# A change to a kernel

A Trainium2 kernel in Tile for eight cores. Each change is traced through the code before it is run; then its result is given, and at the end why.

## The inputs

From the reference program:

~~~python
kernel_name = 'mk_seq_preln_d1_jaxref_r8_4159b4'
~~~

The reference program's inputs, by name, type and shape, before any split over the cores:

~~~text
L0_attn_x: bfloat16 [8, 256, 256]
L0_attn_log_decay: bfloat16 [16]
L0_attn_Wq: bfloat16 [256, 256]
L0_attn_Wk: bfloat16 [256, 256]
L0_attn_Wv: bfloat16 [256, 256]
L0_attn_Wo: bfloat16 [256, 256]
L0_attn_Wg1: bfloat16 [256, 16]
L0_attn_Wg2: bfloat16 [16, 256]
L0_attn_norm_w: bfloat16 [256]
L0_ffn_router_w: bfloat16 [256, 8]
L0_ffn_gate_w: bfloat16 [8, 256, 512]
L0_ffn_up_w: bfloat16 [8, 256, 512]
L0_ffn_down_w: bfloat16 [8, 512, 256]
~~~

## The kernel

This version passes the check below.

~~~python
import concourse.bass as bass
from concourse import mybir
BF = mybir.dt.bfloat16
F32 = mybir.dt.float32
F16 = mybir.dt.float16
I32 = mybir.dt.int32
AF = mybir.ActivationFunctionType
ALU = mybir.AluOpType
AX = mybir.AxisListType
EPS = 1e-5
BIG = 16384.0
GROUP = [list(range(8))]
def input_shard_spec():
    return {"L0_attn_x": (("core_a", "core_b", "hbm"), None, None)}
def kernel(tc, ins, outs):
    nc = tc.nc
    V, S, G, T = nc.vector, nc.scalar, nc.gpsimd, nc.tensor
    out = outs[0]
    i = {k[3:]: v for k, v in ins.items()}
    with tc.sbuf_pool(name="sb", bufs=1) as sb, tc.psum_pool(name="ps", bufs=8) as pp, tc.manual_schedule():
        def st(shape, dt, name):
            return sb.tile(shape, dt, name=name)
        def pt(dt=F32):
            return pp.tile([128, 512 if dt == F32 else 1024], dt, name="ps", tag="ps")
        x = st([128, 2, 256], BF, "x")
        nc.sync.dma_start(out=x[:], in_=i["attn_x"][0].rearrange("(a p) d -> p a d", p=128))
        ldb = st([128, 16], BF, "ldb")
        nc.scalar.dma_start(out=ldb[:], in_=i["attn_log_decay"][:][None, :].broadcast_to([128, 16]))
        def wload(eng, name, cols):
            t = st([128, 2, cols], BF, "w_" + name)
            eng.dma_start(out=t[:], in_=i[name].rearrange("(k p) e -> p k e", p=128))
            return t
        wq = wload(nc.sync, "attn_Wq", 256)
        wk = wload(nc.sync, "attn_Wk", 256)
        wv = st([128, 2, 272], BF, "wv")
        nc.sync.dma_start(out=wv[:, :, 0:256], in_=i["attn_Wv"].rearrange("(k p) e -> p k e", p=128))
        nc.sync.dma_start(out=wv[:, :, 256:272], in_=i["attn_Wg1"].rearrange("(k p) e -> p k e", p=128))
        wg2 = st([16, 256], BF, "wg2")
        nc.sync.dma_start(out=wg2[:], in_=i["attn_Wg2"][:, :])
        wo = wload(nc.sync, "attn_Wo", 256)
        rw = wload(nc.sync, "ffn_router_w", 8)
        nw16 = st([128, 2], BF, "nw16")
        nc.sync.dma_start(out=nw16[:], in_=i["attn_norm_w"].rearrange("(a p) -> p a", a=2))
        gw = st([128, 8, 2, 512], BF, "gw")
        uw = st([128, 8, 2, 512], BF, "uw")
        dw = st([128, 8, 4, 256], BF, "dw")
        for e in range(8):
            nc.sync.dma_start(out=gw[:, e], in_=i["ffn_gate_w"][e].rearrange("(k p) f -> p k f", p=128))
            nc.sync.dma_start(out=uw[:, e], in_=i["ffn_up_w"][e].rearrange("(k p) f -> p k f", p=128))
            nc.sync.dma_start(out=dw[:, e], in_=i["ffn_down_w"][e].rearrange("(k p) f -> p k f", p=128))
        small = dict(allow_small_or_imprecise_dtypes=True)
        onesb = st([128, 512], BF, "onesb")
        V.memset(onesb[:], 1.0)
        scr = st([128, 2], F32, "scr")
        V.memset(scr[:], 0.0)
        def table(func):
            S.activation(scr[:, 1:2], scr[:, 0:1], func)
        def warm(n, cols=512):
            p = pt()
            for _ in range(n):
                T.matmul(p[:, 0:cols], lhsT=onesb[:, 0:128], rhs=onesb[:, 0:cols], start=True, stop=True)
        table(AF.Exp)
        warm(3)
        onesf = st([128, 128], F32, "onesf")
        V.memset(onesf[:], 1.0)
        meanw = st([128, 128], BF, "meanw")
        V.memset(meanw[:], 1.0 / 256.0)
        blk = st([128, 8, 16], F32, "blk")
        V.memset(blk[:], 1.0)
        mhalf = st([128, 2], F32, "mhalf")
        V.memset(mhalf[:], -0.5)
        epst = st([128, 2], F32, "epst")
        V.memset(epst[:, 0:1], EPS)
        V.memset(epst[:, 1:2], EPS * 306.25)
        idb = st([128, 128], BF, "idb")
        G.affine_select(out=idb[:], in_=onesb[:, 0:128], pattern=[[-1, 128]], compare_op=ALU.is_equal, fill=0.0, base=0, channel_multiplier=1)
        dif = st([128, 32], F32, "dif")
        G.iota(dif[:], pattern=[[4, 32]], base=0, channel_multiplier=-1, **small)
        V.tensor_scalar(dif[:], dif[:], -3.0, None, ALU.max)
        c03 = st([128, 4], F32, "c03")
        G.iota(c03[:], pattern=[[1, 4]], base=0, channel_multiplier=0, **small)
        c41 = st([128, 32], F32, "c41")
        G.iota(c41[:], pattern=[[4, 32]], base=1, channel_multiplier=0, **small)
        for c, b in ((1, 0), (-1, 15)):
            G.affine_select(out=blk[:], in_=blk[:], pattern=[[-16 * c, 8], [0, 16]], compare_op=ALU.is_ge, fill=0.0, base=b, channel_multiplier=c)
        idf = st([128, 128], F32, "idf")
        G.affine_select(out=idf[:], in_=onesf[:], pattern=[[-1, 128]], compare_op=ALU.is_equal, fill=0.0, base=0, channel_multiplier=1)
        vz = st([128, 2, 2, 8, 32], F32, "vz")
        V.memset(vz[:].rearrange("p a b c d -> p (a b c d)"), 0.0)
        xt = st([128, 2, 256], BF, "xt")
        pxt = pt(BF)
        for k in range(2):
            for t in range(2):
                T.transpose(pxt[:, 256 * k + 128 * t : 256 * k + 128 * t + 128], x[:, t, 128 * k : 128 * k + 128], idb[:])
        S.copy(xt[:].rearrange("p a b -> p (a b)"), pxt[:, 0:512])
        def ln_var(srcs, nm):
            mv = st([128, 2, 2], F32, "mv" + nm)
            bs = [st([128, 6], F32, f"bs{nm}{t}") for t in range(2)]
            for t in range(2):
                V.bn_stats(bs[t][:], srcs[t])
            for t in range(2):
                V.bn_aggr(mv[:, t], bs[t][:])
            return mv
        mv1 = ln_var([x[:, 0], x[:, 1]], "1")
        rstd = st([128, 2], F32, "rstd")
        V.tensor_scalar(rstd[:], mv1[:, :, 1], EPS, None, ALU.add)
        ee = st([128, 648], F32, "ee")
        dpa = ee[:, 0:512].rearrange("p (a b) -> p a b", a=16)
        dqa = ee[:, 512:576].rearrange("p (a b) -> p a b", a=16)
        qa = ee[:, 576:640].rearrange("p (a b) -> p a b", a=2)
        qb = ee[:, 640:648].rearrange("p (a b) -> p a b", a=2)
        def outer(eng, dst, l, r):
            n, m = dst.shape[1], dst.shape[2]
            eng.tensor_tensor(dst, l.unsqueeze(2).broadcast_to([128, n, m]), r.unsqueeze(1).broadcast_to([128, n, m]), ALU.mult)
        ldm = st([128, 2, 8], F32, "ldm")
        ldc = st([128, 2], F32, "ldc")
        outer(G, dpa[:, 0:8], ldb[:, 0:8], dif[:])
        G.tensor_tensor(ldm[:], ldb[:].rearrange("p (a b) -> p a b", a=2), blk[:, :, 0].unsqueeze(1).broadcast_to([128, 2, 8]), ALU.mult)
        outer(G, dqa, ldb[:], c03[:])
        G.tensor_tensor(rstd[:], rstd[:], mhalf[:], ALU.pow)
        S.activation(ee[:, 0:256], ee[:, 0:256], AF.Exp)
        outer(V, dpa[:, 8:16], ldb[:, 8:16], dif[:])
        V.tensor_reduce(ldc[:], ldm[:], AX.X, ALU.add)
        outer(V, qa, ldc[:], c41[:])
        outer(V, qb, ldc[:], c03[:])
        S.activation(ee[:, 256:648], ee[:, 256:648], AF.Exp)
        warm(1)
        pmean = pt()
        for k in range(2):
            T.matmul(pmean[:, 0:256], lhsT=meanw[:], rhs=xt[:, k, :], start=(k == 0), stop=(k == 1))
        xc = st([128, 2, 256], F32, "xc")
        xhi = st([128, 2, 256], BF, "xhi")
        xlo = st([128, 2, 256], BF, "xlo")
        for k in range(2):
            V.tensor_tensor(xc[:, k], xt[:, k], pmean[:, 0:256], ALU.subtract)
            S.copy(xhi[:, k], xc[:, k])
        for k in range(2):
            V.tensor_tensor(xlo[:, k], xc[:, k], xhi[:, k], ALU.subtract)
        table(AF.Silu)
        warm(2)
        pR = pt()
        rb = st([128, 256], F32, "rb")
        for t in range(2):
            T.matmul(pR[:, 128 * t : 128 * t + 128], lhsT=rstd[:, t : t + 1].broadcast_to([128, 128]), rhs=idf[:], start=True, stop=True)
        V.tensor_copy(rb[:], pR[:, 0:256])
        par = st([128, 2], F32, "par")
        V.tensor_reduce(par[:, 0:1], blk[:, 0::2, 0:1].rearrange("p a b -> p (a b)"), AX.X, ALU.add)
        V.tensor_reduce(par[:, 1:2], blk[:, 1::2, 0:1].rearrange("p a b -> p (a b)"), AX.X, ALU.add)
        pq = [pt(), pt()]
        pk = [pt(), pt()]
        def proj_qk(h):
            n = 0
            for k in range(2):
                for xx in (xhi, xlo):
                    for dst, w in ((pq[h], wq), (pk[h], wk)):
                        T.matmul(dst[:, 0:256], lhsT=w[:, k, 128 * h : 128 * h + 128], rhs=xx[:, k, :], start=(n == 0), stop=(n == 3))
                    n += 1
        def proj_tok(dst, w, t):
            n = 0
            for k in range(2):
                for xx in (xhi, xlo):
                    T.matmul(dst, lhsT=xx[:, k, 128 * t : 128 * t + 128], rhs=w[:, k, :], start=(n == 0), stop=(n == 3))
                    n += 1
        proj_qk(0)
        proj_qk(1)
        qT = st([128, 2, 256], F32, "qT")
        ks = st([128, 2, 256], F32, "ks")
        kTm = [st([128, 2, 256], F32, f"kT{j}") for j in range(2)]
        def scale_qk(h):
            V.tensor_tensor(qT[:, h], pq[h][:, 0:256], rb[:], ALU.mult)
            V.tensor_tensor(ks[:, h], pk[h][:, 0:256], rb[:], ALU.mult)
        def silu_qk(h):
            S.activation(qT[:, h], qT[:, h], AF.Silu)
            for j in range(2):
                S.activation(kTm[j][:, h], ks[:, h], AF.Silu, scale=par[:, j : j + 1])
        dm = st([128, 16, 128], F32, "dm")
        def dm_mul(eng, g):
            eng.tensor_tensor(
                dm[:, 2 * g : 2 * g + 2].rearrange("p h (a b) -> p h a b", b=4),
                dpa[:, 2 * g : 2 * g + 2].unsqueeze(3).broadcast_to([128, 2, 32, 4]),
                dqa[:, 2 * g : 2 * g + 2].unsqueeze(2).broadcast_to([128, 2, 32, 4]),
                ALU.mult,
            )
        def dm_sel(g):
            G.affine_select(out=dm[:, 2 * g : 2 * g + 2], in_=dm[:, 2 * g : 2 * g + 2], pattern=[[0, 2], [1, 128]], compare_op=ALU.is_ge, fill=0.0, base=0, channel_multiplier=-1)
        for g in range(4):
            dm_mul(G, g)
            dm_sel(g)
        scale_qk(0)
        silu_qk(0)
        scale_qk(1)
        silu_qk(1)
        for g in range(4, 8):
            dm_mul(V, g)
            dm_sel(g)
        pv = [pt(), pt()]
        proj_tok(pv[0][:, 0:272], wv, 0)
        scd = st([128, 16, 2, 128], F32, "scd")
        sc = {}
        def scores(h):
            sc[h] = [pt() for _ in range(4)]
            for j in range(2):
                for t in range(2):
                    for g in range(4):
                        T.matmul(
                            sc[h][g][:, 256 * j + 128 * t : 256 * j + 128 * t + 128],
                            lhsT=kTm[j][32 * g : 32 * g + 32, h, 128 * t : 128 * t + 128],
                            rhs=qT[32 * g : 32 * g + 32, h, 128 * t : 128 * t + 128],
                            start=True, stop=True, tile_position=(32 * g, 0),
                        )
        def decay(h, g, how):
            hd = 8 * h + 2 * g
            dmb = dm[:, hd : hd + 2].unsqueeze(2).broadcast_to([128, 2, 2, 128])
            s4 = sc[h][g][:].rearrange("p (j a b) -> p j a b", j=2, a=2)
            if how == "copy":
                S.copy(scd[:, hd : hd + 2], s4)
            elif how == "pool":
                G.tensor_tensor(scd[:, hd : hd + 2], scd[:, hd : hd + 2], dmb, ALU.mult)
            else:
                V.tensor_tensor(scd[:, hd : hd + 2], s4, dmb, ALU.mult)
        scores(0)
        decay(0, 3, "copy")
        decay(0, 3, "pool")
        proj_tok(pv[1][:, 0:272], wv, 1)
        pkt = pt()
        proj_tok(pkt[:, 0:256], wk, 0)
        decay(0, 0, "dve")
        g1 = st([128, 2, 16], F32, "g1")
        ktok = st([128, 16, 16], F32, "ktok")
        ktz = st([128, 2, 8, 32], F32, "ktz")
        G.memset(ktz[:].rearrange("p a b c -> p (a b c)"), 0.0)
        for t in range(2):
            vv = pv[t][:, 0:256].rearrange("p (a j c) -> p j a c", a=8, j=2)
            for j in range(2):
                S.activation(vz[:, t, j, :, 16 * j : 16 * j + 16], vv[:, j], AF.Silu, scale=rstd[:, t : t + 1])
            S.activation(g1[:, t], pv[t][:, 256:272], AF.Copy, scale=rstd[:, t : t + 1])
            if t == 0:
                S.activation(ktok[:], pkt[:, 0:256].rearrange("p (a b) -> p a b", a=16), AF.Silu, scale=rstd[:, 0:1])
        decay(0, 1, "dve")
        decay(0, 2, "dve")
        scores(1)
        for j in range(2):
            G.tensor_tensor(ktz[:, j, :, 16 * j : 16 * j + 16], ktok[:, j::2, :], dm[:, j::2, 127:128].broadcast_to([128, 8, 16]), ALU.mult)
        decay(1, 0, "dve")
        decay(1, 1, "dve")
        qd = st([128, 2, 128], F32, "qd")
        V.tensor_tensor(
            qd[:].rearrange("p h (a b) -> p h a b", b=4), qa.unsqueeze(3).broadcast_to([128, 2, 32, 4]), qb.unsqueeze(2).broadcast_to([128, 2, 32, 4]), ALU.mult
        )
        qdT = st([128, 2, 128], F32, "qdT")
        V.tensor_tensor(qdT[:], qT[:, :, 128:256], qd[:], ALU.mult)
        decay(1, 3, "copy")
        decay(1, 3, "pool")
        decay(1, 2, "dve")
        smk = st([128, 2, 128], F32, "smk")
        wg2f = st([16, 256], F32, "wg2f")
        og = st([128, 2, 256], F32, "og")
        sq = st([128, 2, 256], F32, "sq")
        on = st([128, 2, 256], F32, "on")
        rr = st([128, 2, 16], F32, "rr")
        rre = st([128, 2, 16, 16], F32, "rre")
        po = {}
        def o_T(h, *tt):
            if 0 in tt:
                po[h] = pt()
            for t in tt:
                if t == 1:
                    for g in range(4):
                        gs = slice(32 * g, 32 * g + 32)
                        T.matmul(po[h][gs, 128:256], lhsT=smk[gs, h, gs], rhs=qdT[gs, h], start=True, stop=False, tile_position=(32 * g, 32 * g), skip_group_check=True)
                for j in range(2):
                    for g in range(4):
                        T.matmul(
                            po[h][32 * g : 32 * g + 32, 128 * t : 128 * t + 128],
                            lhsT=vz[:, t, j, 4 * h + g, :],
                            rhs=scd[:, 8 * h + 2 * g + j, t],
                            start=(t == 0 and j == 0), stop=(j == 1), tile_position=(0, 32 * g), skip_group_check=True,
                        )
        def gate_o(h):
            V.scalar_tensor_tensor(og[:, h], th[:, h], 1.0, po[h][:, 0:256], ALU.add, ALU.mult)
            S.activation(sq[:, h], og[:, h], AF.Square)
        def rms(h):
            pms = pt()
            for t in range(2):
                T.matmul(pms[:, 8 * t : 8 * t + 8], lhsT=sq[:, h, 128 * t : 128 * t + 128], rhs=blks[:], start=True, stop=True)
            V.tensor_scalar(rr[:, h], pms[:, 0:16], EPS, None, ALU.add)
            V.reciprocal(rr[:, h], rr[:, h])
            S.activation(rre[:, h], rr[:, h].unsqueeze(2).broadcast_to([128, 16, 16]), AF.Sqrt)
        def norm_o(h):
            prb = pt()
            for t in range(2):
                T.transpose(prb[:, 128 * t : 128 * t + 128], rre[:, h, 8 * t : 8 * t + 8].rearrange("p a b -> p (a b)"), idf[:])
            V.scalar_tensor_tensor(on[:, h], og[:, h], nwh[:, h : h + 1], prb[:, 0:256], ALU.mult, ALU.mult)
        def project(t, h):
            ts = slice(128 * t, 128 * t + 128)
            T.matmul(px[t][:, 0:264], lhsT=on[:, h, ts], rhs=ro[:, h, :], start=False, stop=(h == 1))
        rx = st([128, 2, 272], BF, "rx")
        G.memset(rx[:, 0, 128:256], 0.0)
        G.memset(rx[:, 1, 0:128], 0.0)
        G.tensor_copy(rx[:, 0, 0:128], idb[:])
        G.tensor_copy(rx[:, 1, 128:256], idb[:])
        ro = st([128, 2, 264], F32, "ro")
        G.tensor_copy(ro[:, :, 0:256], wo[:])
        pr = pt()
        for k in range(2):
            T.matmul(pr[:, 0:8], lhsT=onesb[:, 0:128], rhs=rw[:, k, :], start=(k == 0), stop=(k == 1))
        pw = pt(BF)
        woT = st([128, 2, 256], BF, "woT")
        for e in range(2):
            for d in range(2):
                T.transpose(pw[:, 256 * e + 128 * d : 256 * e + 128 * d + 128], wo[:, d, 128 * e : 128 * e + 128], idb[:])
        S.copy(woT[:].rearrange("p a b -> p (a b)"), pw[:, 0:512])
        rcf = st([128, 2, 8], F32, "rcf")
        rm = st([128, 8], F32, "rm")
        V.tensor_scalar(rm[:], pr[:, 0:8], 1.0 / 256.0, None, ALU.mult)
        V.tensor_tensor(rcf[:], rw[:], rm[:].unsqueeze(1).broadcast_to([128, 2, 8]), ALU.subtract)
        V.tensor_copy(rx[:, :, 256:264], rcf[:])
        V.tensor_tensor(rx[:, :, 264:272], rcf[:], rx[:, :, 256:264], ALU.subtract)
        blks = st([128, 8], F32, "blks")
        V.tensor_scalar(blks[:], blk[:, :, 0], 1.0 / 64.0, None, ALU.mult)
        nwh = st([128, 2], F32, "nwh")
        V.tensor_scalar(nwh[:], nw16[:], 0.5, None, ALU.mult)
        S.copy(wg2f[:], wg2[:])
        pg1 = pt()
        g1T = st([16, 256], F32, "g1T")
        for t in range(2):
            T.transpose(pg1[0:16, 128 * t : 128 * t + 128], g1[:, t], idf[:])
        S.copy(g1T[:], pg1[0:16, 0:256])
        o_T(0, 0)
        pkv = pt()
        for h in range(2):
            for j in range(2):
                T.matmul(pkv[:, 128 * h : 128 * h + 128], lhsT=ktz[:, j, 4 * h : 4 * h + 4, :].rearrange("p a b -> p (a b)"), rhs=vz[:, 0, j, 4 * h : 4 * h + 4, :].rearrange("p a b -> p (a b)"), start=(j == 0), stop=(j == 1))
        S.copy(smk[:].rearrange("p a b -> p (a b)"), pkv[:, 0:256])
        pg = pt()
        th = st([128, 2, 256], F32, "th")
        for h in range(2):
            T.matmul(pg[:, 256 * h : 256 * h + 256], lhsT=wg2f[:, 128 * h : 128 * h + 128], rhs=g1T[:], start=True, stop=True)
            S.activation(th[:, h], pg[:, 256 * h : 256 * h + 256], AF.Tanh, scale=0.5)
        table(AF.Sqrt)
        o_T(0, 1)
        gate_o(0)
        w8 = st([128, 8], F32, "w8")
        G.iota(w8[:], pattern=[[-1, 8]], base=8, channel_multiplier=0, **small)
        ut = st([128, 128], BF, "ut")
        G.affine_select(out=ut[:], in_=onesb[:, 0:128], pattern=[[1, 128]], compare_op=ALU.is_gt, fill=0.0, base=0, channel_multiplier=-1)
        eb = st([128, 8], BF, "eb")
        G.iota(eb[:], pattern=[[256, 8]], base=0, channel_multiplier=0, **small)
        G.affine_select(out=eb[:], in_=eb[:], pattern=[[0, 8]], compare_op=ALU.is_equal, fill=0.0, base=0, channel_multiplier=1)
        iov = st([128, 8, 64], F16, "iov")
        G.iota(iov[:], pattern=[[256, 8], [1, 64]], base=0, channel_multiplier=0, **small)
        thr = st([128, 8, 3], F32, "thr")
        G.iota(thr[:], pattern=[[0, 8], [64, 3]], base=64, channel_multiplier=0, **small)
        ovv = st([128, 8, 3], F32, "ovv")
        G.iota(ovv[:], pattern=[[256, 8], [64, 3]], base=64 - int(BIG), channel_multiplier=0, **small)
        ove = st([128, 8, 3], F32, "ove")
        G.iota(ove[:], pattern=[[1, 8], [0, 3]], base=0, channel_multiplier=0, **small)
        one24 = st([128, 24], F32, "one24")
        G.memset(one24[:], 1.0)
        rms(0)
        pwr = pt()
        for d in range(2):
            n = 0
            for e in range(2):
                for j in range(2):
                    T.matmul(pwr[:, 8 * d : 8 * d + 8], lhsT=woT[:, e, 128 * d : 128 * d + 128], rhs=rx[:, e, 256 + 8 * j : 264 + 8 * j], start=(n == 0), stop=(n == 3))
                    n += 1
        V.tensor_copy(ro[:, :, 256:264], pwr[:, 0:16].rearrange("p (d e) -> p d e", d=2))
        o_T(1, 0, 1)
        gate_o(1)
        norm_o(0)
        px = [pt(), pt()]
        for t in range(2):
            ts = slice(128 * t, 128 * t + 128)
            for k in range(2):
                T.matmul(px[t][:, 0:264], lhsT=xt[:, k, ts], rhs=rx[:, k, 0:264], start=(k == 0), stop=False)
                T.matmul(px[t][:, 256:264], lhsT=xt[:, k, ts], rhs=rx[:, k, 264:272], start=False, stop=(k == 1), skip_group_check=True)
        rms(1)
        for t in range(2):
            project(t, 0)
        warm(3, 256)
        norm_o(1)
        warm(3, 256)
        for t in range(2):
            project(t, 1)
        mxz = st([128, 2], F32, "mxz")
        for t in range(2):
            V.tensor_reduce(mxz[:, t : t + 1], px[t][:, 256:264], AX.X, ALU.max)
        mv2 = ln_var([px[0][:, 0:256], px[1][:, 0:256]], "2")
        sd = st([128, 2], F32, "sd")
        sd17 = st([128, 2], F32, "sd17")
        S.activation(sd17[:], mv2[:, :, 1], AF.Sqrt, scale=306.25, bias=epst[:, 1:2])
        S.activation(sd[:], mv2[:, :, 1], AF.Sqrt, bias=epst[:, 0:1])
        warm(7, 256)
        mc = st([128, 2], F32, "mc")
        V.tensor_tensor(mc[:], mxz[:], sd17[:], ALU.min)
        t8 = st([128, 2, 8], F32, "t8")
        wm = st([128, 2], F32, "wm")
        oh = st([128, 2, 8], BF, "oh")
        for t in range(2):
            V.scalar_tensor_tensor(t8[:, t], px[t][:, 256:264], mc[:, t : t + 1], w8[:], ALU.is_ge, ALU.mult)
        rstd2 = st([128, 2], F32, "rstd2")
        V.reciprocal(rstd2[:], sd[:])
        V.tensor_reduce(wm[:], t8[:], AX.X, ALU.max)
        nb2 = st([128, 2], F32, "nb2")
        V.scalar_tensor_tensor(nb2[:], mv2[:, :, 0], -1.0, rstd2[:], ALU.mult, ALU.mult)
        for t in range(2):
            V.tensor_scalar(oh[:, t], w8[:], wm[:, t : t + 1], None, ALU.is_equal)
        hb = st([128, 2, 256], BF, "hb")
        x1 = st([128, 2, 256], F32, "x1")
        for t in range(2):
            S.activation(hb[:, t], px[t][:, 0:256], AF.Identity, scale=rstd2[:, t : t + 1], bias=nb2[:, t : t + 1])
        pc = pt()
        for t in range(2):
            c = pc[:, 8 * t : 8 * t + 8]
            T.matmul(c, lhsT=onesb[:, 0:128], rhs=eb[:], start=True, stop=False)
            if t == 1:
                T.matmul(c, lhsT=onesb[:, 0:128], rhs=oh[:, 0], start=False, stop=False)
            T.matmul(c, lhsT=ut[:], rhs=oh[:, t], start=False, stop=True)
        for t in range(2):
            T.matmul(pc[:, 16:24], lhsT=onesb[:, 0:128], rhs=oh[:, t], start=(t == 0), stop=(t == 1))
        warm(4, 256)
        sl = st([128, 2], F32, "sl")
        tr = st([128, 2, 8], F32, "tr")
        for t in range(2):
            V.scalar_tensor_tensor(tr[:, t], pc[:, 8 * t : 8 * t + 8], 0.0, oh[:, t], ALU.add, ALU.mult, accum_out=sl[:, t : t + 1])
        pm = st([128, 2, 704], BF, "pm")
        for t in range(2):
            V.tensor_scalar(pm[:, t, 0:512], iov[:].rearrange("p a b -> p (a b)"), sl[:, t : t + 1], None, ALU.is_equal)
        xs = st([128, 2, 704], BF, "xs")
        def dispatch(c0, c1):
            w = c1 - c0
            p = pt()
            for d in range(2):
                for t in range(2):
                    T.matmul(p[:, 256 * d : 256 * d + w], lhsT=hb[:, t, 128 * d : 128 * d + 128], rhs=pm[:, t, c0:c1], start=(t == 0), stop=(t == 1))
            S.copy(xs[:, 0, c0:c1], p[:, 0:w])
            V.tensor_copy(xs[:, 1, c0:c1], p[:, 256 : 256 + w])
        dispatch(0, 256)
        dispatch(256, 512)
        def overflow():
            fl = st([128, 24], F32, "fl")
            V.tensor_tensor(fl[:].rearrange("p (e r) -> p e r", r=3), pc[:, 16:24].unsqueeze(2).broadcast_to([128, 8, 3]), thr[:], ALU.is_gt)
            rk = st([128, 24], F32, "rk")
            V.tensor_tensor_scan(rk[:], one24[:], fl[:], 0.0, ALU.mult, ALU.add)
            gk = st([128, 24], F32, "gk")
            V.tensor_tensor(gk[:], rk[:], fl[:], ALU.mult)
            ob = st([128, 3], F32, "ob")
            oe = st([128, 3], F32, "oe")
            t24 = st([128, 6, 24], F32, "t24")
            for c in range(3):
                V.scalar_tensor_tensor(t24[:, c], gk[:], float(c + 1), ovv[:].rearrange("p e r -> p (e r)"), ALU.is_equal, ALU.mult, accum_out=ob[:, c : c + 1])
            for c in range(3):
                V.scalar_tensor_tensor(t24[:, 3 + c], gk[:], float(c + 1), ove[:].rearrange("p e r -> p (e r)"), ALU.is_equal, ALU.mult, accum_out=oe[:, c : c + 1])
            oei = st([128, 3], I32, "oei")
            V.tensor_copy(oei[:], oe[:])
            so = st([128, 2, 3], F32, "so")
            for t in range(2):
                V.tensor_scalar(so[:, t], ob[:], -1.0, sl[:, t : t + 1], ALU.mult, ALU.add)
            V.tensor_scalar(so[:], so[:], -BIG, None, ALU.add)
            for t in range(2):
                for c in range(3):
                    V.tensor_scalar(pm[:, t, 512 + 64 * c : 576 + 64 * c], iov[:, 0, :], so[:, t, c : c + 1], None, ALU.is_equal)
            dispatch(512, 704)
            return oei
        ys = st([128, 7, 256], BF, "ys")
        page = [(128 * k, 128) for k in range(4)] + [(512 + 64 * c, 64) for c in range(3)]
        def gate_up(k, experts):
            pgt = pt()
            pup = pt()
            for dst, w in ((pgt, gw), (pup, uw)):
                for j, e in enumerate(experts):
                    for m in range(4):
                        for kk in range(2):
                            wsel = w[:, e, kk, 128 * m : 128 * m + 128] if isinstance(e, int) else w[:, bass.ds(e, 1), kk, 128 * m : 128 * m + 128]
                            T.matmul(dst[:, 256 * j + 64 * m : 256 * j + 64 * m + 64], lhsT=wsel, rhs=xs[:, kk, page[k][0] + 64 * j : page[k][0] + 64 * j + 64], start=(kk == 0), stop=(kk == 1))
            n = 256 * len(experts)
            sg = sb.tile([128, 512], BF, name="sg", tag="sg", bufs=3)
            hh = sb.tile([128, 512], BF, name="hh", tag="hh", bufs=3)
            S.activation(sg[:, 0:n], pgt[:, 0:n], AF.Silu)
            V.tensor_tensor(hh[:, 0:n], pup[:, 0:n], sg[:, 0:n], ALU.mult)
            return hh
        def down(k, experts, hh):
            py = pt()
            for m in range(4):
                for j, e in enumerate(experts):
                    wsel = dw[:, e, m, :] if isinstance(e, int) else dw[:, bass.ds(e, 1), m, :]
                    T.matmul(py[64 * j : 64 * j + 64, 0:256], lhsT=hh[:, 256 * j + 64 * m : 256 * j + 64 * m + 64], rhs=wsel, start=(m == 0), stop=(m == 3), tile_position=(0, 64 * j), skip_group_check=True)
            w = 64 * len(experts)
            S.copy(ys[0:w, k], py[0:w, 0:256])
        pmT = st([128, 7, 256], BF, "pmT")
        def transposes(ks):
            p = pt(BF)
            for q, k in enumerate(ks):
                s0, w = page[k]
                for t in range(2):
                    T.transpose(p[0:w, 256 * q + 128 * t : 256 * q + 128 * t + 128], pm[:, t, s0 : s0 + w], idb[:])
            w = page[ks[0]][1]
            V.tensor_copy(pmT[0:w, ks[0] : ks[-1] + 1].rearrange("p a b -> p (a b)"), p[0:w, 0 : 256 * len(ks)])
        chunks = [[2 * k, 2 * k + 1] for k in range(4)]
        hh = {0: gate_up(0, chunks[0])}
        hh[1] = gate_up(1, chunks[1])
        oei = overflow()
        down(0, chunks[0], hh[0])
        hh[2] = gate_up(2, chunks[2])
        transposes([0, 1, 2, 3])
        down(1, chunks[1], hh[1])
        hh[3] = gate_up(3, chunks[3])
        for t in range(2):
            S.copy(x1[:, t], px[t][:, 0:256])
        pb = st([128, 2], F32, "pb")
        V.tensor_tensor(pb[:], mc[:], rstd2[:], ALU.mult)
        S.activation(pb[:], pb[:], AF.Tanh, scale=0.5)
        V.tensor_scalar(pb[:], pb[:], 0.5, 0.5, ALU.mult, ALU.add)
        transposes([4, 5, 6])
        down(2, chunks[2], hh[2])
        er = [nc.tensor.value_load(oei[0:1, c : c + 1], min_val=0, max_val=7) for c in range(3)]
        chunks += [[r] for r in er]
        hh[4] = gate_up(4, chunks[4])
        down(3, chunks[3], hh[3])
        hh[5] = gate_up(5, chunks[5])
        down(4, chunks[4], hh[4])
        hh[6] = gate_up(6, chunks[6])
        down(5, chunks[5], hh[5])
        down(6, chunks[6], hh[6])
        ob_t = [st([128, 256], BF, f"ob_t{t}") for t in range(2)]
        every = [st([128, 8, 256], BF, f"every{t}") for t in range(2)]
        pf = [pt(), pt()]
        for k in range(7):
            w = page[k][1]
            for t in range(2):
                T.matmul(pf[t][:, 0:256], lhsT=pmT[0:w, k, 128 * t : 128 * t + 128], rhs=ys[0:w, k], start=(k == 0), stop=(k == 6))
        for t in range(2):
            V.scalar_tensor_tensor(ob_t[t][:], pf[t][:, 0:256], pb[:, t : t + 1], x1[:, t], ALU.mult, ALU.add)
        with tc.collective(replica_groups=GROUP, shared_outs=[every[0][:], every[1][:]], sems=2) as cc:
            recv = cc.sems
            for t in range(2):
                cc.remote_dma_broadcast_einops(every[t][:], ob_t[t][:], remote_sem=recv[t], repeat="R p f -> S p R f")
            for t in range(2):
                cc.wait_inc(recv[t], 16, acquire=[every[t][:]])
                (nc.sync if t == 0 else nc.scalar).dma_start(out=out.rearrange("r (a p) d -> p a r d", p=128)[:, t], in_=every[t][:])
~~~

## The check

Each version is built for the chip and then run in the instruction-level simulator with its race detector on. The run must end, and the outputs must be finite and agree with the reference within bounds. A version can fail by a data race, a semaphore race, a deadlock, NaN or inf, wrong values, a read of memory that it has not written, or a refusal by the build. The simulator fills memory that was never written with NaN and refuses most reads of bytes that still belong to an earlier tile. Tile gives a tile its slot at its first write; tiles of one tag take their slots in the order in which the code first writes them, while other ready work may be reordered; a deadlock over slots is found when the kernel is built.

## Change 1, to the kernel above

~~~diff
--- before.py
+++ after.py
@@ -35,8 +35,12 @@
         wv = st([128, 2, 272], BF, "wv")
         nc.sync.dma_start(out=wv[:, :, 0:256], in_=i["attn_Wv"].rearrange("(k p) e -> p k e", p=128))
         nc.sync.dma_start(out=wv[:, :, 256:272], in_=i["attn_Wg1"].rearrange("(k p) e -> p k e", p=128))
-        wg2 = st([16, 256], BF, "wg2")
-        nc.sync.dma_start(out=wg2[:], in_=i["attn_Wg2"][:, :])
+        wg2 = st([48, 256], BF, "wg2")
+        g1s = st([48, 256], BF, "g1s")
+        G.memset(wg2[:], 0.0)
+        G.memset(g1s[:], 0.0)
+        for r in (0, 32):
+            nc.sync.dma_start(out=wg2[r : r + 16, :], in_=i["attn_Wg2"][:, :])
         wo = wload(nc.sync, "attn_Wo", 256)
         rw = wload(nc.sync, "ffn_router_w", 8)
         nw16 = st([128, 2], BF, "nw16")
@@ -84,6 +88,8 @@
         for c, b in ((1, 0), (-1, 15)):
             G.affine_select(out=blk[:], in_=blk[:], pattern=[[-16 * c, 8], [0, 16]], compare_op=ALU.is_ge, fill=0.0, base=b, channel_multiplier=c)
         idf = st([128, 128], F32, "idf")
+        ktz = st([128, 2, 8, 32], F32, "ktz")
+        G.memset(ktz[:].rearrange("p a b c -> p (a b c)"), 0.0)
         G.affine_select(out=idf[:], in_=onesf[:], pattern=[[-1, 128]], compare_op=ALU.is_equal, fill=0.0, base=0, channel_multiplier=1)
         vz = st([128, 2, 2, 8, 32], F32, "vz")
         V.memset(vz[:].rearrange("p a b c d -> p (a b c d)"), 0.0)
@@ -105,8 +111,8 @@
         rstd = st([128, 2], F32, "rstd")
         V.tensor_scalar(rstd[:], mv1[:, :, 1], EPS, None, ALU.add)
         ee = st([128, 648], F32, "ee")
-        dpa = ee[:, 0:512].rearrange("p (a b) -> p a b", a=16)
-        dqa = ee[:, 512:576].rearrange("p (a b) -> p a b", a=16)
+        dpa = [ee[:, 0:256].rearrange("p (a b) -> p a b", a=8), ee[:, 320:576].rearrange("p (a b) -> p a b", a=8)]
+        dqa = ee[:, 256:320].rearrange("p (a b) -> p a b", a=16)
         qa = ee[:, 576:640].rearrange("p (a b) -> p a b", a=2)
         qb = ee[:, 640:648].rearrange("p (a b) -> p a b", a=2)
         def outer(eng, dst, l, r):
@@ -114,16 +120,16 @@
             eng.tensor_tensor(dst, l.unsqueeze(2).broadcast_to([128, n, m]), r.unsqueeze(1).broadcast_to([128, n, m]), ALU.mult)
         ldm = st([128, 2, 8], F32, "ldm")
         ldc = st([128, 2], F32, "ldc")
-        outer(G, dpa[:, 0:8], ldb[:, 0:8], dif[:])
+        outer(G, dpa[0], ldb[:, 0:8], dif[:])
         G.tensor_tensor(ldm[:], ldb[:].rearrange("p (a b) -> p a b", a=2), blk[:, :, 0].unsqueeze(1).broadcast_to([128, 2, 8]), ALU.mult)
         outer(G, dqa, ldb[:], c03[:])
         G.tensor_tensor(rstd[:], rstd[:], mhalf[:], ALU.pow)
-        S.activation(ee[:, 0:256], ee[:, 0:256], AF.Exp)
-        outer(V, dpa[:, 8:16], ldb[:, 8:16], dif[:])
+        S.activation(ee[:, 0:320], ee[:, 0:320], AF.Exp)
+        outer(V, dpa[1], ldb[:, 8:16], dif[:])
         V.tensor_reduce(ldc[:], ldm[:], AX.X, ALU.add)
         outer(V, qa, ldc[:], c41[:])
         outer(V, qb, ldc[:], c03[:])
-        S.activation(ee[:, 256:648], ee[:, 256:648], AF.Exp)
+        S.activation(ee[:, 320:648], ee[:, 320:648], AF.Exp)
         warm(1)
         pmean = pt()
         for k in range(2):
@@ -177,7 +183,7 @@
         def dm_mul(eng, g):
             eng.tensor_tensor(
                 dm[:, 2 * g : 2 * g + 2].rearrange("p h (a b) -> p h a b", b=4),
-                dpa[:, 2 * g : 2 * g + 2].unsqueeze(3).broadcast_to([128, 2, 32, 4]),
+                dpa[g // 4][:, 2 * (g % 4) : 2 * (g % 4) + 2].unsqueeze(3).broadcast_to([128, 2, 32, 4]),
                 dqa[:, 2 * g : 2 * g + 2].unsqueeze(2).broadcast_to([128, 2, 32, 4]),
                 ALU.mult,
             )
@@ -218,42 +224,13 @@
                 G.tensor_tensor(scd[:, hd : hd + 2], scd[:, hd : hd + 2], dmb, ALU.mult)
             else:
                 V.tensor_tensor(scd[:, hd : hd + 2], s4, dmb, ALU.mult)
-        scores(0)
-        decay(0, 3, "copy")
-        decay(0, 3, "pool")
-        proj_tok(pv[1][:, 0:272], wv, 1)
-        pkt = pt()
-        proj_tok(pkt[:, 0:256], wk, 0)
-        decay(0, 0, "dve")
-        g1 = st([128, 2, 16], F32, "g1")
-        ktok = st([128, 16, 16], F32, "ktok")
-        ktz = st([128, 2, 8, 32], F32, "ktz")
-        G.memset(ktz[:].rearrange("p a b c -> p (a b c)"), 0.0)
-        for t in range(2):
-            vv = pv[t][:, 0:256].rearrange("p (a j c) -> p j a c", a=8, j=2)
-            for j in range(2):
-                S.activation(vz[:, t, j, :, 16 * j : 16 * j + 16], vv[:, j], AF.Silu, scale=rstd[:, t : t + 1])
-            S.activation(g1[:, t], pv[t][:, 256:272], AF.Copy, scale=rstd[:, t : t + 1])
-            if t == 0:
-                S.activation(ktok[:], pkt[:, 0:256].rearrange("p (a b) -> p a b", a=16), AF.Silu, scale=rstd[:, 0:1])
-        decay(0, 1, "dve")
-        decay(0, 2, "dve")
-        scores(1)
-        for j in range(2):
-            G.tensor_tensor(ktz[:, j, :, 16 * j : 16 * j + 16], ktok[:, j::2, :], dm[:, j::2, 127:128].broadcast_to([128, 8, 16]), ALU.mult)
-        decay(1, 0, "dve")
-        decay(1, 1, "dve")
-        qd = st([128, 2, 128], F32, "qd")
-        V.tensor_tensor(
-            qd[:].rearrange("p h (a b) -> p h a b", b=4), qa.unsqueeze(3).broadcast_to([128, 2, 32, 4]), qb.unsqueeze(2).broadcast_to([128, 2, 32, 4]), ALU.mult
-        )
-        qdT = st([128, 2, 128], F32, "qdT")
-        V.tensor_tensor(qdT[:], qT[:, :, 128:256], qd[:], ALU.mult)
-        decay(1, 3, "copy")
-        decay(1, 3, "pool")
-        decay(1, 2, "dve")
-        smk = st([128, 2, 128], F32, "smk")
-        wg2f = st([16, 256], F32, "wg2f")
+        rx = st([128, 2, 272], BF, "rx")
+        ro = st([128, 2, 264], F32, "ro")
+        woT = st([128, 2, 256], BF, "woT")
+        rcf = st([128, 2, 8], F32, "rcf")
+        rm = st([128, 8], F32, "rm")
+        blks = st([128, 8], F32, "blks")
+        nwh = st([128, 2], F32, "nwh")
         og = st([128, 2, 256], F32, "og")
         sq = st([128, 2, 256], F32, "sq")
         on = st([128, 2, 256], F32, "on")
@@ -267,7 +244,7 @@
                 if t == 1:
                     for g in range(4):
                         gs = slice(32 * g, 32 * g + 32)
-                        T.matmul(po[h][gs, 128:256], lhsT=smk[gs, h, gs], rhs=qdT[gs, h], start=True, stop=False, tile_position=(32 * g, 32 * g), skip_group_check=True)
+                        T.matmul(po[h][gs, 128:256], lhsT=smk[gs, 32 * h : 32 * h + 32], rhs=qdT[gs, h], start=True, stop=False, tile_position=(32 * g, 32 * g), skip_group_check=True)
                 for j in range(2):
                     for g in range(4):
                         T.matmul(
@@ -277,7 +254,7 @@
                             start=(t == 0 and j == 0), stop=(j == 1), tile_position=(0, 32 * g), skip_group_check=True,
                         )
         def gate_o(h):
-            V.scalar_tensor_tensor(og[:, h], th[:, h], 1.0, po[h][:, 0:256], ALU.add, ALU.mult)
+            V.scalar_tensor_tensor(og[:, h], th[:, 256 * h : 256 * h + 256], 1.0, po[h][:, 0:256], ALU.add, ALU.mult)
             S.activation(sq[:, h], og[:, h], AF.Square)
         def rms(h):
             pms = pt()
@@ -294,52 +271,84 @@
         def project(t, h):
             ts = slice(128 * t, 128 * t + 128)
             T.matmul(px[t][:, 0:264], lhsT=on[:, h, ts], rhs=ro[:, h, :], start=False, stop=(h == 1))
-        rx = st([128, 2, 272], BF, "rx")
+        scores(0)
+        decay(0, 3, "copy")
+        proj_tok(pv[1][:, 0:272], wv, 1)
+        pkt = pt()
+        proj_tok(pkt[:, 0:256], wk, 0)
+        pr = pt()
+        for k in range(2):
+            T.matmul(pr[:, 0:8], lhsT=onesb[:, 0:128], rhs=rw[:, k, :], start=(k == 0), stop=(k == 1))
+        decay(0, 0, "dve")
+        g1 = st([128, 2, 16], F32, "g1")
+        ktok = st([128, 16, 16], F32, "ktok")
+        def silu_v(t):
+            vv = pv[t][:, 0:256].rearrange("p (a j c) -> p j a c", a=8, j=2)
+            for j in range(2):
+                S.activation(vz[:, t, j, :, 16 * j : 16 * j + 16], vv[:, j], AF.Silu, scale=rstd[:, t : t + 1])
+            S.activation(g1[:, t], pv[t][:, 256:272], AF.Copy, scale=rstd[:, t : t + 1])
+        silu_v(0)
+        S.activation(ktok[:], pkt[:, 0:256].rearrange("p (a b) -> p a b", a=16), AF.Silu, scale=rstd[:, 0:1])
+        S.activation(rm[:], pr[:, 0:8], AF.Copy, scale=1.0 / 256.0)
+        silu_v(1)
+        decay(0, 1, "dve")
+        decay(0, 2, "dve")
+        decay(0, 3, "pool")
+        scores(1)
+        for j in range(2):
+            V.tensor_tensor(ktz[:, j, :, 16 * j : 16 * j + 16], ktok[:, j::2, :], dm[:, j::2, 127:128].broadcast_to([128, 8, 16]), ALU.mult)
+        qd = st([128, 2, 128], F32, "qd")
+        G.tensor_tensor(
+            qd[:].rearrange("p h (a b) -> p h a b", b=4), qa.unsqueeze(3).broadcast_to([128, 2, 32, 4]), qb.unsqueeze(2).broadcast_to([128, 2, 32, 4]), ALU.mult
+        )
+        pg1 = pt()
+        for t in range(2):
+            T.transpose(pg1[0:16, 128 * t : 128 * t + 128], g1[:, t], idf[:])
+        S.copy(g1s[0:16], pg1[0:16, 0:256])
+        decay(1, 3, "copy")
+        decay(1, 0, "dve")
+        V.tensor_tensor(g1s[32:48], pg1[0:16, 0:256], g1s[0:16], ALU.subtract)
+        pkv = pt()
+        for h in range(2):
+            for g in range(4):
+                for j in range(2):
+                    T.matmul(
+                        pkv[32 * g : 32 * g + 32, 32 * h : 32 * h + 32], lhsT=ktz[:, j, 4 * h + g, :], rhs=vz[:, 0, j, 4 * h + g, :],
+                        start=(j == 0), stop=(j == 1), tile_position=(0, 32 * g), skip_group_check=True,
+                    )
+        smk = st([128, 64], F32, "smk")
+        S.copy(smk[:], pkv[:, 0:64])
+        o_T(0, 0)
+        pg = pt()
+        th = st([128, 512], F32, "th")
+        for h in range(2):
+            T.matmul(pg[:, 256 * h : 256 * h + 256], lhsT=wg2[:, 128 * h : 128 * h + 128], rhs=g1s[:], start=True, stop=True)
+        S.activation(th[:], pg[:], AF.Tanh, scale=0.5)
+        table(AF.Sqrt)
+        qdT = st([128, 2, 128], F32, "qdT")
+        V.tensor_tensor(qdT[:], qT[:, :, 128:256], qd[:], ALU.mult)
+        decay(1, 3, "pool")
+        decay(1, 1, "dve")
+        decay(1, 2, "dve")
         G.memset(rx[:, 0, 128:256], 0.0)
         G.memset(rx[:, 1, 0:128], 0.0)
         G.tensor_copy(rx[:, 0, 0:128], idb[:])
         G.tensor_copy(rx[:, 1, 128:256], idb[:])
-        ro = st([128, 2, 264], F32, "ro")
+        G.tensor_tensor(rcf[:], rw[:], rm[:].unsqueeze(1).broadcast_to([128, 2, 8]), ALU.subtract)
+        G.tensor_copy(rx[:, :, 256:264], rcf[:])
+        G.tensor_tensor(rx[:, :, 264:272], rcf[:], rx[:, :, 256:264], ALU.subtract)
         G.tensor_copy(ro[:, :, 0:256], wo[:])
-        pr = pt()
-        for k in range(2):
-            T.matmul(pr[:, 0:8], lhsT=onesb[:, 0:128], rhs=rw[:, k, :], start=(k == 0), stop=(k == 1))
+        o_T(0, 1)
+        gate_o(0)
         pw = pt(BF)
-        woT = st([128, 2, 256], BF, "woT")
         for e in range(2):
             for d in range(2):
                 T.transpose(pw[:, 256 * e + 128 * d : 256 * e + 128 * d + 128], wo[:, d, 128 * e : 128 * e + 128], idb[:])
+        o_T(1, 0, 1)
         S.copy(woT[:].rearrange("p a b -> p (a b)"), pw[:, 0:512])
-        rcf = st([128, 2, 8], F32, "rcf")
-        rm = st([128, 8], F32, "rm")
-        V.tensor_scalar(rm[:], pr[:, 0:8], 1.0 / 256.0, None, ALU.mult)
-        V.tensor_tensor(rcf[:], rw[:], rm[:].unsqueeze(1).broadcast_to([128, 2, 8]), ALU.subtract)
-        V.tensor_copy(rx[:, :, 256:264], rcf[:])
-        V.tensor_tensor(rx[:, :, 264:272], rcf[:], rx[:, :, 256:264], ALU.subtract)
-        blks = st([128, 8], F32, "blks")
         V.tensor_scalar(blks[:], blk[:, :, 0], 1.0 / 64.0, None, ALU.mult)
-        nwh = st([128, 2], F32, "nwh")
         V.tensor_scalar(nwh[:], nw16[:], 0.5, None, ALU.mult)
-        S.copy(wg2f[:], wg2[:])
-        pg1 = pt()
-        g1T = st([16, 256], F32, "g1T")
-        for t in range(2):
-            T.transpose(pg1[0:16, 128 * t : 128 * t + 128], g1[:, t], idf[:])
-        S.copy(g1T[:], pg1[0:16, 0:256])
-        o_T(0, 0)
-        pkv = pt()
-        for h in range(2):
-            for j in range(2):
-                T.matmul(pkv[:, 128 * h : 128 * h + 128], lhsT=ktz[:, j, 4 * h : 4 * h + 4, :].rearrange("p a b -> p (a b)"), rhs=vz[:, 0, j, 4 * h : 4 * h + 4, :].rearrange("p a b -> p (a b)"), start=(j == 0), stop=(j == 1))
-        S.copy(smk[:].rearrange("p a b -> p (a b)"), pkv[:, 0:256])
-        pg = pt()
-        th = st([128, 2, 256], F32, "th")
-        for h in range(2):
-            T.matmul(pg[:, 256 * h : 256 * h + 256], lhsT=wg2f[:, 128 * h : 128 * h + 128], rhs=g1T[:], start=True, stop=True)
-            S.activation(th[:, h], pg[:, 256 * h : 256 * h + 256], AF.Tanh, scale=0.5)
-        table(AF.Sqrt)
-        o_T(0, 1)
-        gate_o(0)
+        gate_o(1)
         w8 = st([128, 8], F32, "w8")
         G.iota(w8[:], pattern=[[-1, 8]], base=8, channel_multiplier=0, **small)
         ut = st([128, 128], BF, "ut")
@@ -366,9 +375,6 @@
                     T.matmul(pwr[:, 8 * d : 8 * d + 8], lhsT=woT[:, e, 128 * d : 128 * d + 128], rhs=rx[:, e, 256 + 8 * j : 264 + 8 * j], start=(n == 0), stop=(n == 3))
                     n += 1
         V.tensor_copy(ro[:, :, 256:264], pwr[:, 0:16].rearrange("p (d e) -> p d e", d=2))
-        o_T(1, 0, 1)
-        gate_o(1)
-        norm_o(0)
         px = [pt(), pt()]
         for t in range(2):
             ts = slice(128 * t, 128 * t + 128)
@@ -376,11 +382,12 @@
                 T.matmul(px[t][:, 0:264], lhsT=xt[:, k, ts], rhs=rx[:, k, 0:264], start=(k == 0), stop=False)
                 T.matmul(px[t][:, 256:264], lhsT=xt[:, k, ts], rhs=rx[:, k, 264:272], start=False, stop=(k == 1), skip_group_check=True)
         rms(1)
+        norm_o(0)
+        warm(4, 256)
         for t in range(2):
             project(t, 0)
-        warm(3, 256)
         norm_o(1)
-        warm(3, 256)
+        warm(4, 256)
         for t in range(2):
             project(t, 1)
         mxz = st([128, 2], F32, "mxz")
~~~

### Trace

1. Hunks in diff order.
   - `wg2` becomes [48,256] BF, with a new `g1s` [48,256] BF. Both are zeroed on G, then two DMAs fill rows 0:16 and 32:48 of `wg2`.
   - `ktz` and its memset move ahead of the `idf` select.
   - `ee` is re-cut: `dpa` becomes a list, `dqa` moves to columns 256:320, and the Exp splits become 0:320 and 320:648.
   - `dm_mul` indexes the list.
   - The middle block is removed. Allocations of `rx`, `ro`, `woT`, `rcf`, `rm`, `blks`, `nwh` are hoisted.
   - `o_T` reads `smk[gs, 32*h:...]`; `gate_o` reads a flat `th`.
   - The block is rewritten in a new order: `pr` earlier, `silu_v`, `rm` on S, `ktz` on V, `qd` on G, hi/lo `g1s`, a 32-column `pkv`, one Tanh, `rx`/`rcf` on G, `o_T(1,0,1)` and `gate_o(1)` earlier.
   - `norm_o(0)` moves after `rms(1)`; the warm counts become 4.

2. `wg2` and `g1s`. `G.memset(wg2[:], 0.0)` covers all 48 rows, and the DMAs then overwrite 0:16 and 32:48 as tracked write-after-write on one tile. Rows 16:32 stay zero. In `g1s`, rows 0:16 come from `S.copy(g1s[0:16], pg1[0:16, 0:256])` and rows 32:48 from the V subtract; rows 16:32 stay zero. The matmul contracts K=48: `wg2ᵀ·hi + 0·0 + wg2ᵀ·lo`. Since `wg2` is BF data, the old FP32 copy held the same values; hi plus lo leaves about 2^-17 relative error in `g1`. No unwritten byte enters the product.

3. Is `V.tensor_tensor(g1s[32:48], pg1[0:16, 0:256], g1s[0:16], ALU.subtract)` legal? It has one PSUM input and one SBUF input, both starting at partition 0; the Trainium skill allows at most one PSUM tensor input, so that holds. The output starts at partition 32, a quadrant boundary. The Trainium skill's model of held Vector instructions treats output and input start quadrants separately, which fits such a shift but is not a direct permission. There are not two SBUF inputs, so the quadrant hang does not arise. S and V both read `pg1`'s bank, but V also reads what S writes into `g1s[0:16]`, so V waits for S to complete. The collision question closes on that read.

4. `ee` re-cut. `dpa[0]` is 0:256 (8·32), `dqa` 256:320 (16·4), `dpa[1]` 320:576 (8·32), `qa` 576:640, `qb` 640:648. No overlap, and the total is 648. Before `S.activation(ee[:, 0:320]...)`, G has written `dpa[0]` and `dqa`. Before the second Exp, V has written `dpa[1]`, `qa` and `qb`. Each element is exponentiated once: `dqa` leaves the second range because that now starts at 320.
   In `dm_mul`, g=0 takes `dpa[0][:,0:2]`, g=3 takes `dpa[0][:,6:8]`, g=4 takes `dpa[1][:,0:2]`, g=7 takes `dpa[1][:,6:8]`. `dqa` stays indexed 2g over 16. These match the old heads.

5. `pkv`. The old code made 128×128 products and used only diagonal blocks `smk[gs, h, gs]`. Block (g,h) now is `ktz[:, j, 4h+g, :]ᵀ · vz[:, 0, j, 4h+g, :]` in rows 32g, columns 32h, summed over j. For g=0,h=0 it lands at [0:32,0:32]; for g=3,h=1 at [96:128,32:64]. `smk[gs, 32*h:32*h+32]` reads exactly that block.
   Does h=1's `start=True` destroy h=0? The skill says a first matmul clears bits, not data, over bank and quadrant; h=0's j=0,1 pair for that quadrant has already finished, so its data remain. The columns are disjoint. `pkv[:, 0:64]` is written on all 128 partitions before the copy. All eight blocks use row position 0, so these writes use different column tiles, which may share a bank.

6. `ktz` on V: the G memset now runs far ahead, and V writes `16*j:16*j+16` from `ktok[:, j::2, :]` and `dm[:, j::2, 127:128]`. `ktok` is written by S, and all 16 `dm` heads have been selected by G earlier. The zero halves remain. All operands are SBUF.

7. Work on G must avoid PSUM. `qd` reads `qa` and `qb` from `ee`. `rcf` reads `rw` and `rm`, and `rm` was moved to SBUF by S from `pr`. `decay(..., "pool")` reads `scd`, filled by the S copy. `rx` and `ro` are SBUF. G therefore has no PSUM operand.

8. Names used by closures. `o_T(0, 0)` does not reach the t==1 branch; `smk` is bound before it anyway, and `qdT` before `o_T(0, 1)`. `th` is bound and written before `gate_o(0)`. `blks` is written before `rms(0)`, and `nwh` before `norm_o(0)`. `woT` is copied before `pwr` reads it; `rx[:, :, 256:272]` is written on G before it. `ro[:, :, 256:264]` is written by V before `project`. `on[:, 0]` is written by `norm_o(0)` before `project(t, 0)`.

9. Score decay coverage. For h=0: copy 3, dve 0, 1, 2, pool 3, all before `o_T(0, 0)`. For h=1: copy 3, dve 0, pool 3, dve 1, 2, all before `o_T(1, 0, 1)`. Each of the four groups is multiplied by `dm` once.

10. PSUM slots, 8 in the tag, with live tiles counted at each first write. `pv[0]` plus `scores(0)` is 5; after the copy of group 3, 4 remain. `pv[1]`, `pkt`, `pr` bring the count to 7. Their readers then drain `pv[0]`, `pkt`, `pr`, `pv[1]` and the other scores to 0. `scores(1)` gives 4, `pg1` 5; after `decay(1,3,"copy")`, `decay(1,0)` and the subtract, 2 remain. `pkv` makes 3, then 2; `po[0]` 3; `pg` 4, then 3. Two decays and `gate_o(0)` bring it to 0. `pw` and `po[1]` make 2. Later `px` holds 2, with `pms`, `prb` and warm tiles one at a time. The peak of 7 fits.
    A deadlock would need a tile whose release lies behind a later request in program order; each release above precedes the request that needs its slot.

11. Cross-engine cycles: in the printed order every read follows its write, for example V's `ktz` after S's `ktok`, T's `pkv` after V's `ktz`, S's `smk` copy after T, and T's `o_T(0,1)` after S and V. Per-engine order follows the text, so waits point backward.

12. `th` and `pg`. Two start=True matmuls write columns 0:256 and 256:512 of one bank; the second leaves the first's data. One Tanh reads all 512 after both. `gate_o(h)` takes `256*h:256*h+256`, the same half as before.

13. SBUF: `wg2f`, `g1T` and most of `smk` are gone and 512 bytes of `g1s` arrive, so use falls. `ktz` is moved, not duplicated.

14. Weighing: no race, slot cycle or unwritten read was found, and no numeric change beyond the small error in `g1` of step 2. The riskiest new access is the V subtract into `g1s[32:48]` from partition 0. Its bank ordering closes through `g1s[0:16]`, its start is a quadrant start, and its remaining rows are closed by `G.memset(g1s[:], 0.0)`. The small residual is a builder objection to that shift or to K=48. The forecast is a pass.

Verdict before the run: it passes the check (chance of passing: 88 in 100).

### Result

The version passed the check.

## Why change 1 passed

A near version read memory that it had not written, or went out of bounds:

~~~text
concourse.bass_interp.WorkerFailure: Worker process crashed during simulation: 1 (exit code 1), 2 (exit code 1), 3 (exit code 1), 4 (exit code 1), 5 (exit code 1), 6 (exit code 1), 7 (exit code 1), 8 (exit code 1)
Worker 1 raised RuntimeError: Attempt to read data for sbuf tensor g1s_114 (id: 12) accessed memory that's partially uninitialized
(The other workers' errors are in this exception's `raised`, and on stderr.)
~~~

From that version to this one:

~~~diff
--- before.py
+++ after.py
@@ -38,5 +38,6 @@
         wg2 = st([48, 256], BF, "wg2")
         g1s = st([48, 256], BF, "g1s")
-        V.memset(wg2[:], 0.0)
+        G.memset(wg2[:], 0.0)
+        G.memset(g1s[:], 0.0)
         for r in (0, 32):
             nc.sync.dma_start(out=wg2[r : r + 16, :], in_=i["attn_Wg2"][:, :])
~~~

The easiest place to break was the contraction over 48 rows in `lhsT=wg2[:, 128 * h : 128 * h + 128], rhs=g1s[:]`. `g1s` gets data in rows 0:16 from `S.copy(g1s[0:16], pg1[0:16, 0:256])` and in rows 32:48 from the V subtract. Nothing else writes rows 16:32, yet the matmul reads all 48. `G.memset(g1s[:], 0.0)` gives those rows zeros, and `G.memset(wg2[:], 0.0)` does the same for `wg2`, whose DMAs fill only 0:16 and 32:48. The product over rows 16:32 is then zero times zero.

The near version lacks the `g1s` memset; its `wg2` memset is on V. Its message says that a read of `g1s_114` "accessed memory that's partially uninitialized". The message does not name the reading instruction; by the code it is this matmul, since the only other read of `g1s`, the subtract, takes only the copied rows 0:16. Zeros in `wg2` do not help: the rule for an operand of such a matmul, from the message and the stated check, is that reading unwritten bytes fails, and NaN times zero would not be zero either.

The other risks close in code: the `ee` ranges are disjoint, and `smk[gs, 32 * h : 32 * h + 32]` reads the blocks that `pkv` wrote.

The trace in hindsight. The forecast was right. Step 2 decided it: "rows 16:32 stay zero" in both operands, closed by the two memsets. Step 10 holds: "Their readers then drain `pv[0]`, `pkt`, `pr`, `pv[1]` and the other scores to 0" is right to leave out `pq` and `pk`, which `scale_qk` had read before, so its peak of 7 stands. Its "`pg1` 5; after `decay(1,3,"copy")`, `decay(1,0)` and the subtract, 2 remain" recounts correctly. Its "Two decays and `gate_o(0)` bring it to 0" is correct too: the 3 are `po[0]` and two score tiles. Step 5 is loose where it says that its eight blocks "use different column tiles": there are four, and the `h` = 0 and `h` = 1 blocks of one `g` share `tile_position=(0, 32 * g)`; its conclusion stands, since all are in one row tile and their columns are disjoint. Step 13's "most of `smk` are gone and 512 bytes of `g1s` arrive" also holds. The result settles step 14's doubt about the builder accepting the shifted output and K=48; the chip was not run.

To carry over. When a contraction is padded so that operands are filled only in separate row bands, check that the gap rows of both operands are written before the matmul reads them; zeros in one operand alone do not suffice.
